# A change to a kernel

A Trainium2 kernel in raw Bass. Each change is traced through the code before it is run; then its result is given, and at the end why.

## The inputs

From the reference program:

~~~python
kernel_name = 'mk_cond_seq_d1_seqx_r2_a43de0'
~~~

The reference program's inputs, by name, type and shape:

~~~text
x: float32 [16, 512, 512]
cond_1024: float32 [16, 512]
mask_BxSxSx11_ik0: int32 [16, 512, 512, 11]
L0_cond_W_self: float32 [512, 1024]
L0_cond_b_self: float32 [512]
L0_cond_w_bias: float32 [11]
L0_cond_b_bias: float32 []
L0_cond_Wq: float32 [2, 512, 512]
L0_cond_bq: float32 [2, 512]
L0_cond_Wk: float32 [2, 512, 512]
L0_cond_bk: float32 [2, 512]
L0_cond_Wout: float32 [2, 16, 32, 512]
L0_cond_bout: float32 [2, 512]
~~~

## The kernel

This version passes the check below. Parts that the changes do not touch are left out, as marked.

~~~python
from contextlib import ExitStack
import concourse.bass as bass
import numpy as np
from concourse import mybir
F32 = mybir.dt.float32
F32R = mybir.dt.float32r
I32 = mybir.dt.int32
ALU = mybir.AluOpType
ACT = mybir.ActivationFunctionType
AX_X = mybir.AxisListType.X
P = 128
F = 512
FC = F // P
N = 512
T = N // P
M = 20
L = 11
H = 16
DH = F // H
D = 2
H4 = P // DH
HG = H // H4
GD = HG * D
BLK = H4 * M
S = GD * BLK
SH = S // 2
QG = HG * H4
MA = 16
MR = M - MA
WC = HG + 1
XL = 2
FL = 1
G2 = HG // 2
GU = FC * G2
LG = 3
# ... lines 36 to 39 left out
def build(nc, B, a, out):
    KV = B * M
    VB_ROWS = (P // M) * M
    v_chunks = [(r, min(VB_ROWS, KV - r)) for r in range(0, KV, VB_ROWS)]
    with ExitStack() as ctx:
        def sb(name, shape, dt=F32, stack=ctx):
            return stack.enter_context(nc.sbuf_tensor(name, shape, dt))
        def sem(name):
            return ctx.enter_context(nc.semaphore(name))
        gen = ctx.enter_context(nc.psum_tensor("gen", [P, 2, 512], F32))
        aff = ctx.enter_context(nc.psum_tensor("aff", [P, 2, 2, 512], F32))
        tp = ctx.enter_context(nc.psum_tensor("tp", [P, 2, 512], F32))
        w1h, w1l = sb("w1h", [P, FC, F], F32R), sb("w1l", [P, FC, F], F32R)
        wq = sb("wq", [P, HG, D, F])
        ident = sb("ident", [P, P])
        wb = sb("wb", [P, L + 1])
        qb = sb("qb", [P, FC, B])
        bself = sb("bself", [P, FC])
        nz = sb("nz", [P, N])
        vrc, pmask = sb("vrc", [P, DH]), sb("pmask", [P, HG])
        bosum = sb("bosum", [P, HG])
# ... lines 61 to 112 left out
        kh = pro["wself"][:].rearrange("p w c f -> p (w c f)")[:, 0:B * GD * M].rearrange("p (b g m) -> p b g m", b=B, g=GD)
        z1_flat = z1[:].rearrange("p t s -> p (t s)")[:, 0:FC * N]
        xn0 = z1_flat.rearrange("p (t f) -> p t f", t=T)
        vsb = z1_flat.rearrange("p (s h d g e) -> p s h d g e", s=2, h=H4, d=D, g=HG)
        sfh, sfl = sb("sfh", [P, FC, N], F32R), sb("sfl", [P, FC, N], F32R)
        sff = [sb("sff0", [P, FC, N])]
        gh, gl = sb("gh", [P, GB, FC, S], F32R), sb("gl", [P, GB, FC, S], F32R)
# ... lines 120 to 126 stand in the diff
        c_dram = nc.dram_tensor("c_scratch", (B, S), F32, kind="Internal").ap()
        v_dram = nc.dram_tensor("v_scratch", (H4 * D, B, M, HG * DH), F32, kind="Internal").ap()
        nz_dram = nc.dram_tensor("nz_scratch", (B, N), F32, kind="Internal").ap()
        s_small, s_late, s_q_in, s_w2, s_kvx = sem("small_in"), sem("small_late_in"), sem("q_in"), sem("w2_in"), sem("kvx_in")
        s_w1 = [sem("w1_in0"), sem("w1_in1"), sem("w1_in2"), sem("w1_in3")]
        s_wk = [sem("wk_in0"), sem("wk_in1"), sem("wk_in2"), sem("wk_in3")]
        s_wo, s_wq, s_id = sem("wo_in"), sem("wq_in"), sem("ident_in")
        s_zero, s_w1h, s_w1l, s_kvh, s_kvl = sem("zeroed"), sem("w1_high"), sem("w1_low"), sem("kvx_high"), sem("kvx_low")
        s_wkh, s_wkl, s_woh, s_wol = sem("wk_high"), sem("wk_low"), sem("wo_high"), sem("wo_low")
        s_onesr, s_one, s_q, s_qrow, s_qt, s_qb = (sem("ones_set"), sem("one_set"), sem("q_ready"), sem("q_rows"),
                                                    sem("q_transposed"), sem("qb_done"))
        s_kvs, s_kvq = sem("kv_sums"), sem("kv_query")
        s_sfk, s_sfkf, s_sfkh, s_sfkl = sem("kv_feat"), sem("kv_feat_full"), sem("kv_feat_high"), sem("kv_feat_low")
        s_kp, s_k, s_cp, s_c4 = sem("k_ready"), sem("k_done"), sem("bqk_ready"), sem("bqk_done")
        s_bqp, s_bqd, s_bh, s_bl = sem("bq_with_bself"), sem("bq_blocks"), sem("bqk_high"), sem("bqk_low")
# ... lines 142 to 148 stand in the diff
        s_xh, s_xl, s_xl1 = sem("x_high_done"), sem("x_low_done"), sem("x_low_done1")
        s_sf, s_sfq, s_sfh, s_sfl, s_sfl2 = (sem("sf_ready"), sem("sf_query_added"), sem("sf_high_done"), sem("sf_low_done"),
                                              sem("sf_low_done2"))
        s_bd = sem("k_blocks_done")
        s_g, s_gh, s_gl = sem("g_ready"), sem("g_high_done"), sem("g_low_done")
        s_aff, s_z, s_mx = sem("scores_ready"), sem("z_done"), sem("max_done")
        s_sub, s_exp, s_sum, s_rcp, s_wr, s_w = (sem("shifted"), sem("exp_done"), sem("sum_done"),
                                           sem("recip_done"), sem("rest_weights_done"), sem("weights_done"))
        s_tp, s_wt, s_wt3 = sem("transposed"), sem("wt_copied"), sem("last_wt_copied")
        s_vr, s_pv, s_u, s_relu, s_ya, s_y = (sem("v_rest_done"), sem("attn_ready"), sem("sum_sf_done"),
                                        sem("relu_done"), sem("x_added"), sem("out_done"))
        s_sub3, s_w3, s_bs, s_y3 = sem("last_shifted"), sem("last_weights_done"), sem("last_bosum_added"), sem("last_out_done")
        s_prod, s_vred, s_cond, s_neg, s_bx = (sem("label_prod"), sem("label_sum"), sem("cond_done"),
# ... lines 162 to 172 left out
        XP = 2
# ... lines 174 to 177 left out
        def g_bank(pair, u, r):
            return aff[:, u % G2, r, 0:sizes[pair] * SH // 2].rearrange("p (b g e) -> p b g e", b=sizes[pair], g=2)
        def key_bank(g):
            return (gen if g % 4 < 2 else tp)[:, g % 2, 0:KV]
        def pv_bank(b, h):
            if b == B - 1:
                return aff[:, h // 2, h % 2, :]
# ... lines 185 to 190 stand in the diff
            return (s_wt3, k // 2 + 1) if k % 2 else (s_wt, chunk(B - 1, k // 2 + 1))
# ... lines 192 to 200 stand in the diff
            if b < B - 1 and c == WC - 1:
                return gen[:, 0, :]
            if c == WC - 1:
                return tp[:, 1, :]
            return tp[:, c % 2, :]
# ... lines 206 to 209 left out
        def _(sp):
            def load_x(b):
                sp.dma_start(x[:].rearrange("p c n -> p (c n)"), a["x"][bass.ds(b, 1)].rearrange("o p c n -> p (o c n)")).then_inc(s_xin, 16)
            def load_rows(b, half):
                sp.dma_start(xn[:], a["xn"][bass.ds(b, 1), :, 2 * half:2 * half + 2].rearrange("o p t f -> p (o t) f")).then_inc(s_xnin, 16)
# ... lines 215 to 220 left out
            def load_mask(b):
                sp.dma_start(msk[:].rearrange("p t d m l -> p t (d m l)"),
                             a["mask"][bass.ds(b, 1)].rearrange("o t p e -> p (o t) e")).then_inc(s_mskin, 16)
# ... lines 224 to 254 left out
            load_mask(0)
            load_rows(1, 0)
            sp.wait_ge(s_xl, FC)
            load_x(1)
            sp.wait_ge(s_k, GD)
# ... lines 260 to 269 stand in the diff
            def store_values(c):
                r, nr = v_chunks[c]
# ... lines 272 to 276 left out
            sp.wait_ge(s_rsum, 3)
# ... lines 278 to 281 left out
            sp.wait_ge(s_neg, 3)
            load_mask(1)
            store_nonzero(1)
            load_rows(2, 0)
# ... lines 286 to 288 left out
            sp.wait_ge(s_neg, 6)
            load_mask(2)
# ... lines 291 to 313 stand in the diff
                    load_nonzero(b + 2)
# ... lines 315 to 332 stand in the diff
            def ones_product():
                nc.tensor.matmul(tp[:, 0, :].rearrange("p (a b) -> p a b", a=FC), ones_r[:], ones_r[:].unsqueeze(1).to_broadcast([P, FC, P]),
# ... lines 335 to 339 left out
            def query():
                pe.wait_ge(s_q_in, 16)
                pe.wait_ge(s_w2, 16)
                for c in range(FC):
                    mm = nc.tensor.matmul(gen[0:B, 0, :], qT[:, c, :], w2T[:, c, :], start=(c == 0), stop=(c == FC - 1))
                mm.then_inc(s_q, 1)
            def query_columns():
                pe.wait_ge(s_id, 16)
                pe.wait_ge(s_qrow, 1)
                for f in range(FC):
                    mm = nc.tensor.transpose(gen[:, 0, f * B:(f + 1) * B], qrow[:, f * P:(f + 1) * P], ident[0:B, 0:B])
                mm.then_inc(s_qt, 1)
            def key_self_feat():
                pe.wait_ge(s_onesr, 1)
                for c in range(FC):
                    pe.wait_ge(s_kvl, c + 1)
                    nc.tensor.matmul(gen[:, 1, 0:KV], ones_r[:], kvh[:, c, :], start=(c == 0), stop=False)
                    mm = nc.tensor.matmul(gen[:, 1, 0:KV], ones_r[:], kvl[:, c, :], start=False, stop=(c == FC - 1))
# ... lines 358 to 368 left out
                for f in range(FC):
                    for c in range(2, FC):
                        mm = sums(f, c)
                    mm.then_inc(s_sfk, 1)
            def keys():
# ... lines 374 to 380 left out
                for c in range(FC):
                    pe.wait_ge(s_wkl, c + 1)
                    for g in range(4):
                        cols = slice((g // D) * P, (g // D + 1) * P)
                        mm = nc.tensor.matmul(key_bank(g), wkl[:, c, g % D, cols], sfkvh[:, c, :], start=False, stop=(c == FC - 1))
                        if c == FC - 1:
                            mm.then_inc(s_kp, 1)
                for g in range(4, GD):
                    pe.wait_ge(s_k, g - 3)
                    cols = slice((g // D) * P, (g // D + 1) * P)
                    for c in range(FC):
                        mm = parts(key_bank(g), (wkh[:, c, g % D, cols], wkl[:, c, g % D, cols]),
                                   (sfkvh[:, c, :], sfkvl[:, c, :]), c == 0, c == FC - 1)
                    mm.then_inc(s_kp, 1)
            def bias_products():
                pe.wait_ge(s_bqd, 1)
                for g in range(GD):
                    pe.wait_ge(s_bl, g + 1)
                    nc.tensor.matmul(aff[0:D * QG, 0, 0, 0:KV], bqr[:, g, :], bh[:, g, :], start=(g == 0), stop=False)
                    mm = nc.tensor.matmul(aff[0:D * QG, 0, 0, 0:KV], bqr[:, g, :], bl[:, g, :], start=False, stop=(g == GD - 1))
                mm.then_inc(s_cp, 1)
            def values(c, d):
# ... lines 403 to 408 left out
                for f in range(FC):
                    if n == 0:
                        pe.wait_ge(s_wol, f + 1)
                    mm = parts(tp[0:nr, d, :], (sfkvh[:, f, r:r + nr], sfkvl[:, f, r:r + nr]), (woh[:, f, d, :], wol[:, f, d, :]),
                               f == 0, f == FC - 1)
                mm.then_inc(s_vp, 1)
# ... lines 415 to 419 left out
            def self_feat(n, f, between=None):
                if f >= 2:
                    pe.wait_ge(s_sfq, n * FC + (f - 1))
                elif n >= 2:
                    pe.wait_ge(s_u, (n - 2) * HG + (f + 1))
# ... lines 425 to 434 stand in the diff
                    if between is not None and c == KEYS[f]:
                        for k in range(G2):
                            key_products(between, G2 * f + k)
            def key_products(pair, u, first=False):
                f, k = u // G2, u % G2
# ... lines 440 to 443 left out
                if u >= 2:
                    pe.wait_ge(s_gl, pair * GU + (u - 1))
                for hg in (2 * k, 2 * k + 1):
                    for d in range(D):
                        for r in range(2):
                            rows = slice(r * P // 2, (r + 1) * P // 2)
                            bank = aff[:, k, r, 0:sizes[pair] * SH // 2].rearrange("p (b g h d m) -> p g d b h m", b=sizes[pair], g=2, h=2, d=D)
                            mm = nc.tensor.matmul(bank[:, hg % 2, d], wq[rows, hg, d, f * P:(f + 1) * P], bd[rows, hg * D + d, 0:sizes[pair]],
                                                  start=True, stop=True)
                mm.then_inc(s_g, 1)
            def last_scores(b, slot):
                t = T - 1
                pe.wait_ge(s_z, b * T + (t - 1))
                for half in range(2):
                    for f in range(FC):
                        sh, sl = sfh[:, f, t * P:(t + 1) * P], sfl[:, f, t * P:(t + 1) * P]
                        for i, (s, g) in enumerate(((sh, gh), (sh, gl), (sl, gh))):
                            mm = nc.tensor.matmul(aff[:, t % 2, half, 0:SH], s, g[:, b - starts[group(b)], f, half * SH:(half + 1) * SH],
# ... lines 462 to 472 stand in the diff
                            pe.wait_ge(s_sfl, b * FL + FL)
                        sh, sl = sfh[:, f, t * P:(t + 1) * P], sfl[:, f, t * P:(t + 1) * P]
                        for i, (s, g) in enumerate(((sh, gh), (sh, gl), (sl, gh))):
                            for half in range(2):
                                mm = nc.tensor.matmul(aff[:, t % 2, half, 0:SH], s, g[:, b - starts[group(b)], f, half * SH:(half + 1) * SH],
                                                      start=(f == 0 and i == 0), stop=(f == FC - 1 and i == 2))
                    mm.then_inc(s_aff, 1)
            def transposes(b, slot, c):
# ... lines 481 to 486 left out
                for t in range(T):
                    if c == 0:
                        pe.wait_ge(s_w, b * T + (t + 1))
                    mm = nc.tensor.transpose(wt_bank(b, c)[:, t * P:(t + 1) * P], zr[:, t, :] if c == 0 else z[slot][:, t, (c - 1) * P:c * P],
                                             ident[:])
                mm.then_inc(s_tp, 1)
            def last_transposes(b, slot, t):
                for c in LAST_ORDER[:WC - 1]:
# ... lines 495 to 505 left out
                    mm = nc.tensor.transpose(wt_bank(b, c)[:, t * P:(t + 1) * P], src, ident[:])
                    if t == T - 1:
                        mm.then_inc(s_tp, 1)
            def last_chunk(b, slot):
                pe.wait_ge(*last_wt(1))
                pe.wait_ge(s_w3, 2)
                for t in range(T):
                    src = z[slot if t < T - 1 else 1 - slot]
                    mm = nc.tensor.transpose(wt_bank(b, WC - 1)[:, t * P:(t + 1) * P], src[:, t, (WC - 2) * P:(WC - 1) * P], ident[:])
                mm.then_inc(s_tp, 1)
# ... lines 516 to 522 stand in the diff
                    pe.wait_ge(s_wt, chunk(b, WC))
                    pe.wait_ge(s_sfq, (b + 1) * FC + FC)
                else:
# ... lines 526 to 532 stand in the diff
                        pe.wait_ge(*last_wt(j + 1))
# ... lines 534 to 540 stand in the diff
            query()
            key_self_feat()
# ... lines 543 to 599 left out
        def _(act):
# ... lines 601 to 604 left out
            def row_sums(n, half, count):
                act.wait_ge(s_xnin, count)
                act.wait_ge(s_nzc, n)
                for t in range(2):
                    last = nc.scalar.activation(xn[:, t, :], xn[:, t, :], ACT.Copy, accum_out=rsum[:, 2 * half + t:2 * half + t + 1])
                last.then_inc(s_rsum, 1)
            def edge_terms(n):
                act.wait_ge(s_cond, n + 1)
                nc.scalar.activation(cond[:], cond[:], ACT.Relu).then_inc(s_neg, 1)
                act.wait_ge(s_neg, n * 3 + 1)
                nc.scalar.activation(cond[:], cond[:], ACT.Relu, scale=-1.0, bias=one[:, 0:1]).then_inc(s_neg, 1)
                act.wait_ge(s_neg, n * 3 + 2)
                nc.scalar.activation(prod[:, :, :, L], cond[:], ACT.Identity, scale=NEG, bias=wb[:, L:L + 1]).then_inc(s_neg, 1)
            def labels(n, some):
                for l in some:
                    last = nc.scalar.activation(prod[:, :, :, l], msk[:, :, :, :, l].rearrange("p t d m -> p t (d m)"), ACT.Copy, scale=wb[:, l:l + 1])
# ... lines 621 to 627 stand in the diff
                    r = slice(h * DH, (h + 1) * DH)
                    last = nc.scalar.activation(bd[r, :, 0:sizes[pair], h % 2, :], khc[r, 0:sizes[pair]].rearrange("p b g m -> p g b m"), ACT.Copy)
                last.then_inc(s_bd, 1)
            def evict_g(pair, u):
                act.wait_ge(s_g, pair * GU + (u + 1))
                for r in range(2):
                    hi = nc.scalar.activation(g_part(gh, pair, u, r), g_bank(pair, u, r), ACT.Copy)
# ... lines 635 to 652 stand in the diff
                if c == 0 and d == 0:
                    act.wait_ge(s_rsum, 2)
                if c >= 2 and d == 0:
                    act.wait_ge(s_vst[c - 2], 16)
                nc.scalar.activation(vsb[0:nr, c % 2, :, d], tp[0:nr, d, :].rearrange("p (g h e) -> p h g e", g=HG, h=H4), ACT.Copy).then_inc(s_vc, 1)
            act.wait_ge(s_kvx, 16)
            for c in range(FC):
                nc.scalar.activation(kvh[:, c], kvx[:, c], ACT.Copy).then_inc(s_kvh, 1)
            for c in range(FC):
                act.wait_ge(s_w1[c], 16)
                nc.scalar.activation(w1h[:, c], w1raw[:, c], ACT.Copy).then_inc(s_w1h, 1)
# ... lines 664 to 670 left out
            def key_feat_high(c):
                act.wait_ge(s_sfkf, c + 1)
                nc.scalar.activation(sfkvh[:, c, :], sfkv[:, c].rearrange("p b m -> p (b m)"), ACT.Identity,
                                     bias=bself[:, c:c + 1]).then_inc(s_sfkh, 1)
# ... lines 675 to 730 left out
            evict_g(0, 7)
            act.wait_ge(s_mskin, 32)
            act.wait_ge(s_vred, D)
            labels(1, range(0, L, LG))
            copy_values(2, 1)
            act.wait_ge(s_sf, FC)
# ... lines 737 to 797 stand in the diff
                evict_wt(b, 2)
# ... lines 799 to 812 stand in the diff
        @block.vector
        def _(dve):
            def row_sums(n, half, src, s_in, count):
                dve.wait_ge(s_in, count)
                nc.vector.tensor_reduce(rsum[:, 2 * half:2 * half + 2], src, AX_X, ALU.add).then_inc(s_rsum, 1)
            def nonzero(n, stored):
                dve.wait_ge(s_rsum, n * 2 + 2)
                if stored:
                    dve.wait_ge(s_nzst, n * 16)
                nc.vector.tensor_scalar(nzc[:], rsum[:], 0.0, None, ALU.not_equal).then_inc(s_nzc, 1)
# ... lines 823 to 834 stand in the diff
                for r in range(2):
                    lo = nc.vector.tensor_tensor(g_part(gl, pair, u, r), g_bank(pair, u, r), g_part(gh, pair, u, r).bitcast(F32), ALU.subtract)
# ... lines 837 to 843 stand in the diff
                nc.vector.tensor_tensor(zt, zt, mx[:, t, :].unsqueeze(2).to_broadcast([P, D * QG, M]), ALU.subtract).then_inc(s_sub3, 1)
            def last_normalise(b, slot, t):
                dve.wait_ge(s_rcp, b * T + (t + 1))
                for g in (slice(0, QG), slice(QG, D * QG)):
                    nc.vector.tensor_tensor(z[1 - slot][:, t, 0:HG * P].rearrange("p (g m) -> p g m", m=MA)[:, g],
                                            z[slot][:, t, :].rearrange("p (g m) -> p g m", m=M)[:, g, 0:MA],
# ... lines 850 to 859 stand in the diff
                    dve.wait_ge(s_neg, n * 3 + 3)
                nc.vector.tensor_reduce(bx[:, :, d, :], prod[:, :, d * M:(d + 1) * M], AX_X, ALU.add).then_inc(s_vred, 1)
            def label_mask(n):
                dve.wait_ge(s_mskin, n * 16 + 16)
                nc.vector.tensor_reduce(cond[:].rearrange("p t (d m) -> p t d m", d=D), msk[:], AX_X, ALU.add).then_inc(s_cond, 1)
            def shift(b, slot, t):
                dve.wait_ge(s_aff, b * T + (t + 1))
                dve.wait_ge(s_bx, b * T + (t + 1))
                zt = z[slot][:, t, :].rearrange("p (s e) -> p s e", s=2)
                nc.vector.tensor_tensor(zt, aff[:, t % 2, :, 0:SH], zt, ALU.add).then_inc(s_z, 1)
                dve.wait_ge(s_z, b * T + (t + 1))
                nc.vector.tensor_reduce(mx[:, t, :], z[slot][:, t, :].rearrange("p (g m) -> p g m", m=M), AX_X, ALU.max).then_inc(s_mx, 1)
# ... lines 872 to 879 left out
            def total(b, slot, t):
                dve.wait_ge(s_exp, b * T + (t + 1))
                nc.vector.tensor_reduce(rcp[:, t, :], z[slot][:, t, :].rearrange("p (g m) -> p g m", m=M), AX_X, ALU.add).then_inc(s_sum, 1)
                dve.wait_ge(s_sum, b * T + (t + 1))
                nc.vector.reciprocal(rcp[:, t, :], rcp[:, t, :]).then_inc(s_rcp, 1)
# ... lines 885 to 954 left out
            def bias_low(g):
                dve.wait_ge(s_bqp, g + 1)
                dve.wait_ge(s_bh, g + 1)
                nc.vector.scalar_tensor_tensor(bl[:, g, :].rearrange("p (b m) -> p b m", m=M), kh[:, :, g, :], bqp[:, g:g + 1],
                                               bh[:, g, :].bitcast(F32).rearrange("p (b m) -> p b m", m=M), ALU.mult, ALU.subtract).then_inc(s_bl, 1)
            for g in range(FC):
                bias_low(g)
            for g in range(FC, GD):
# ... lines 963 to 969 stand in the diff
            dve.wait_ge(s_nzc, 1)
            row_sums(1, 0, xn[:], s_xnin, 16)
            g_low(0, 0)
            g_low(0, 1)
            add_query(0, 0, 2)
            g_low(0, 2)
# ... lines 976 to 980 left out
            g_low(0, 4)
            g_low(0, 5)
            add_query(0, 0, 3)
            label_mask(1)
            dve.wait_ge(s_cst, 16)
# ... lines 986 to 1014 stand in the diff
                shift(n, other, 0)
                for j in range(HG):
                    add_sf(b, slot, j)
            def batch(b, slot, i, ahead):
                if b == 0:
# ... lines 1020 to 1031 stand in the diff
                    last_shift(b, slot, 0)
                    last_shift(b, slot, 1)
                    last_sub_max(b, slot, 3)
                    total(b, slot, 2)
                    total(b, slot, 3)
                    last_normalise(b, slot, 3)
                    for c in LAST_ORDER[1::2]:
                        last_evict_wt(c)
                    last_out(b, slot, 1)
                    last_out(b, slot, 2)
                    last_out(b, slot, 3)
# ... lines 1043 to 1072 stand in the diff
            batches(batch)
        @block.gpsimd
        def _(pool):
            def x_low(n, c):
                pool.wait_ge(s_xh, n * FC + (c + 1))
# ... lines 1078 to 1084 stand in the diff
                    bx[:, t].rearrange("p d m -> p (d m)").unsqueeze(1).to_broadcast([P, QG, D * M]), ALU.add).then_inc(s_bx, 1)
            def heads(v, t, m):
                return v[:, t, :].unsqueeze(2).to_broadcast([P, D * QG, m])
            def zt(slot, t):
                return z[slot][:, t, :].rearrange("p (g m) -> p g m", m=M)
            def sub_max(b, slot, t):
                pool.wait_ge(s_mx, b * T + (t + 1))
                nc.gpsimd.tensor_tensor(zt(slot, t), zt(slot, t), heads(mx, t, M), ALU.subtract).then_inc(s_sub, 1)
            def normalise_rest(b, slot, t):
                pool.wait_ge(s_rcp, b * T + (t + 1))
                nc.gpsimd.tensor_tensor(zr[:, t, :].rearrange("p (q m j) -> p q m j", m=MR, j=HG),
                                        z[slot][:, t, :].rearrange("p (j q m) -> p q m j", j=HG, m=M)[:, :, MA:, :],
                                        rcp[:, t, :].rearrange("p (j q) -> p q j", j=HG).unsqueeze(2).to_broadcast([P, H4 * D, MR, HG]),
                                        ALU.mult).then_inc(s_wr, 1)
            def normalise(b, slot, t):
                pool.wait_ge(s_wr, b * T + (t + 1))
                nc.gpsimd.tensor_tensor(z[slot][:, t, 0:HG * P].rearrange("p (g m) -> p g m", m=MA), zt(slot, t)[:, :, 0:MA],
                                        heads(rcp, t, MA), ALU.mult).then_inc(s_w, 1)
            def value_rest(b):
# ... lines 1104 to 1112 stand in the diff
                x_low(0, c)
            sf_low(0, 0, 0)
            sf_low(0, 0, 1)
            sf_low(0, 0, 2)
            pool.wait_ge(s_vred, D)
# ... lines 1118 to 1122 left out
            def batch(b, slot, i, ahead):
                n, other = b + 1, 1 - slot
                if b == 0:
                    sub_max(0, 0, 0)
                    bias(0, 0, 3)
                    x_low(1, 0)
                    sub_max(0, 0, 1)
                    normalise_rest(0, 0, 0)
                    x_low(1, 1)
# ... lines 1132 to 1146 stand in the diff
                normalise_rest(b, slot, 2)
                normalise(b, slot, 2)
# ... lines 1149 to 1156 stand in the diff
                    pool.wait_ge(s_vred, n * D + D)
                    pool.wait_ge(s_cin, n * 16 + 16)
# ... lines 1159 to 1168 stand in the diff
    import concourse.bacc as bacc
    from concourse.bass_utils import run_bass_kernel_spmd
    f32 = np.float32
    B = x.shape[0]
# ... lines 1173 to 1215 left out
~~~

## The check

Each version is built for the chip and then run in the instruction-level simulator with its race detector on. The run must end, and the outputs must be finite and agree with the reference within bounds. A version can fail by a data race, a semaphore race, a deadlock, NaN or inf, wrong values, a read of memory that it has not written, or a refusal by the build. The simulator fills memory that was never written with NaN and refuses most reads of bytes that still belong to an earlier tile.

## Change 1, to the kernel above

~~~diff
--- before.py
+++ after.py
@@ -120,7 +120,7 @@
         z = [sb("z0", [P, T, S]), z1]
         zr = sb("zr", [P, T, P])
         sff.append(sb("sff1", [P, FC, N]))
-        wt = sb("wt", [P, WC, N])
+        sff.append(sb("sff2", [P, FC, N]))
         va = sb("va", [P, HG, DH])
         vr = sb("vr", [P, HG, DH])
         kh_dram = nc.dram_tensor("kh_scratch", (P, B * GD * M), F32, kind="Internal").ap()
@@ -142,7 +142,8 @@
         s_vp, s_vc, s_bo = sem("v_ready"), sem("v_copied"), sem("bout_sum")
         s_cst, s_vst = sem("bqk_stored"), [sem("v_stored0"), sem("v_stored1"), sem("v_stored2")]
         s_xin = sem("x_in")
-        s_out = [sem("out_stored0"), sem("out_stored1")]
+        s_out = [sem("out_stored0"), sem("out_stored1"), sem("out_stored2")]
+        s_kst = [sem("kh_stored0"), sem("kh_stored1")]
         s_mskin, s_khin, s_cin, s_vin = sem("mask_in"), sem("kh_in"), sem("bqk_in"), sem("v_in")
         s_xn0, s_xnin, s_rsum, s_nzc, s_nzst, s_nzin = (sem("rows0_in"), sem("rows_in"), sem("row_sums"), sem("nonzero_rows"), sem("nonzero_stored"),
                                                  sem("nonzero_in"))
@@ -185,6 +186,8 @@
             return (gen if h < 2 else tp)[:, h % 2, :]
         def chunk(b, c):
             return b * WC + c
+        def wt(b, c):
+            return zr[:] if c == 0 else z[b % 2][:, :, (c - 1) * P:c * P]
         LAST_ORDER = (1, 2, 0, 3, 4)
         def last_wt(c):
             k = LAST_ORDER.index(c)
@@ -192,9 +195,11 @@
         def last_tp(c):
             return chunk(B - 1, LAST_ORDER.index(c) + 1)
         def x_lows(n, c):
-            if n < 2:
-                return n * FC + (min(c + 1, XP) if n == 1 else c + 1)
-            return (n - 1) * FC + XP + (c + 1)
+            if n == 0:
+                return s_xl, c + 1
+            if n == 1:
+                return (s_xl, FC + c + 1) if c < XP else (s_xl1, c + 1 - XP)
+            return (s_xl, FC + XP + (n - 2) * (FC - 1) + c + 1) if c < FC - 1 else (s_xl1, XP + n - 1)
         def wt_bank(b, c):
             if b == B - 1 and c in (2, 3):
                 return gen[:, c - 2, :]
@@ -260,10 +265,10 @@
             half = B * GD * M // 2
             for s in range(2):
                 sp.dma_start(kh_dram[:, s * half:(s + 1) * half],
-                             kh.rearrange("p b g m -> p (b g m)")[:, s * half:(s + 1) * half]).then_inc(s_out[s], 16)
+                             kh.rearrange("p b g m -> p (b g m)")[:, s * half:(s + 1) * half]).then_inc(s_kst[s], 16)
             store_nonzero(0)
             for s in range(2):
-                sp.wait_ge(s_out[s], 16)
+                sp.wait_ge(s_kst[s], 16)
             load_k(0)
             load_nonzero(0)
             v_rows = v_dram.rearrange("q b m e -> (b m) q e")
@@ -291,23 +296,31 @@
             for c in range(len(v_chunks)):
                 sp.wait_ge(s_vst[c], 16)
             load_v(0)
+            def store_out(b):
+                sp.wait_ge(s_ya, b * 16 + 16)
+                sp.dma_start(out[bass.ds(b, 1)].rearrange("o p c n -> p (o c n)"),
+                             sff[b % 3][:].rearrange("p c n -> p (c n)")).then_inc(s_out[b % 3], 16)
             def batch(b, slot, i, ahead):
                 if b in starts[:-1]:
                     sp.wait_ge(s_bd, group(b) + 1)
                     load_k(group(b) + 1)
-                if ahead == 2:
-                    sp.wait_ge(s_rsum, b * 2 + 5)
-                    load_rows(b + 2, 1)
                 if ahead >= 1:
                     sp.wait_ge(s_bx, b * T + T)
                     load_c(b + 1)
                 if ahead == 2:
-                    sp.wait_ge(s_xl, x_lows(b + 1, FC - 1))
+                    for c in (FC - 2, FC - 1):
+                        sp.wait_ge(*x_lows(b + 1, c))
                     if b == 0:
-                        sp.wait_ge(s_xl1, FC - XP)
+                        sp.wait_ge(*x_lows(1, XP - 1))
                     load_x(b + 2)
-                    sp.wait_ge(s_neg, b * 3 + 9)
-                    load_mask(b + 3)
+                    sp.wait_ge(s_rsum, b * 2 + 5)
+                    load_rows(b + 2, 1)
+                    if b > 0:
+                        sp.wait_ge(s_prod, (b + 2) * LG)
+                        load_mask(b + 2)
+                if b > 0:
+                    store_out(b - 1)
+                if ahead == 2:
                     store_nonzero(b + 2)
                     load_rows(b + 3, 0)
                     sp.wait_ge(s_sfq, b * FC + 2 * FC)
@@ -315,18 +328,16 @@
                 if ahead >= 1:
                     sp.wait_ge(s_pv, b * HG + HG)
                     load_v(b + 1)
-                    sp.wait_ge(s_ya, b * 16 + 16)
-                    sp.dma_start(out[bass.ds(b, 1)].rearrange("o p c n -> p (o c n)"),
-                                 sff[slot][:].rearrange("p c n -> p (c n)")).then_inc(s_out[slot], 16)
                 else:
                     for j in (1, 2, 0, 3):
                         if j == 0:
                             sp.wait_ge(s_y, 1)
                         else:
                             sp.wait_ge(s_y3, j)
-                        sp.dma_start(out[b, :, j], sff[slot][:, j, :]).then_inc(s_out[slot], 16)
-                    sp.wait_ge(s_out[0], (B // 2) * 16 + 16)
-                    sp.wait_ge(s_out[1], (B // 2 - 1) * 16 + HG * 16 + 16)
+                        sp.dma_start(out[b, :, j], sff[b % 3][:, j, :]).then_inc(s_out[b % 3], 16)
+                    for k in range(3):
+                        stored = len(range(k, B, 3))
+                        sp.wait_ge(s_out[k], (stored - 1 + HG if k == b % 3 else stored) * 16)
             batches(batch)
         @block.tensor
         def _(pe):
@@ -425,10 +436,7 @@
                 cols = slice(f * P, (f + 1) * P)
                 for c in range(FC):
                     if f == 0:
-                        if n == 1 and c >= XP:
-                            pe.wait_ge(s_xl1, c + 1 - XP)
-                        else:
-                            pe.wait_ge(s_xl, x_lows(n, c))
+                        pe.wait_ge(*x_lows(n, c))
                     mm = parts(gen[:, f % 2, :], (w1h[:, c, cols], w1l[:, c, cols]), (xh[:, c, :], xl[:, c, :]), c == 0, c == FC - 1)
                     if c == FC - 1:
                         mm.then_inc(s_sf, 1)
@@ -462,11 +470,12 @@
                                                   start=(f == 0 and i == 0), stop=(f == FC - 1 and i == 2))
                     mm.then_inc(s_aff, 1)
             def scores(b, slot, pair, tiles):
-                pe.wait_ge(s_gl, pair * GU + GU)
                 for t in tiles:
                     if b > 0 or t >= 2:
                         pe.wait_ge(s_z, b * T + (t - 1))
                     for f in range(FC):
+                        if t == 0:
+                            pe.wait_ge(s_gl, pair * GU + (f + 1) * G2)
                         if t == 0 and f < FC - FL:
                             pe.wait_ge(s_sfl2, b * (FC - FL) + (f + 1))
                         elif t == 0:
@@ -516,7 +525,7 @@
             def start_sum(b, slot, j):
                 pe.wait_ge(s_z, b * T + (T - 1 if j < 2 else T + j - 2))
                 pe.wait_ge(s_bs, j + 1)
-                nc.tensor.matmul(pv_bank(b, j), ident[:], sff[slot][:, j, :], start=True, stop=False)
+                nc.tensor.matmul(pv_bank(b, j), ident[:], sff[b % 3][:, j, :], start=True, stop=False)
             def attend_rest(b, slot):
                 pe.wait_ge(s_vr, b + 1)
                 if b < B - 1:
@@ -526,7 +535,7 @@
                     pe.wait_ge(*last_wt(0))
                 for h in range(H4):
                     r = slice(h * DH, (h + 1) * DH)
-                    nc.tensor.matmul(pv_bank(b, h), vr[r].rearrange("p j e -> p (j e)"), wt[r, 0, :], start=(b < B - 1), stop=False)
+                    nc.tensor.matmul(pv_bank(b, h), vr[r].rearrange("p j e -> p (j e)"), wt(b, 0)[r], start=(b < B - 1), stop=False)
             def attend(b, chunks):
                 if b == B - 1:
                     for j in chunks:
@@ -534,7 +543,7 @@
                 for h in range(H4):
                     r = slice(h * DH, (h + 1) * DH)
                     for j in chunks:
-                        mm = nc.tensor.matmul(pv_bank(b, h)[j * DH:(j + 1) * DH], va[r, j, :], wt[r, j + 1, :], start=False, stop=True)
+                        mm = nc.tensor.matmul(pv_bank(b, h)[j * DH:(j + 1) * DH], va[r, j, :], wt(b, j + 1)[r], start=False, stop=True)
                     if chunks[-1] == HG - 1:
                         mm.then_inc(s_pv, 1)
             warm()
@@ -621,7 +630,7 @@
                 last.then_inc(s_prod, 1)
             def sf_high(n, slot, f):
                 act.wait_ge(s_sfq, n * FC + (f + 1))
-                nc.scalar.activation(sfh[:, f, :], sff[slot][:, f, :], ACT.Copy).then_inc(s_sfh, 1)
+                nc.scalar.activation(sfh[:, f, :], sff[n % 3][:, f, :], ACT.Copy).then_inc(s_sfh, 1)
             def k_blocks(pair):
                 act.wait_ge(s_khin, pair * 16 + 16)
                 for h in range(H4):
@@ -635,18 +644,20 @@
                 hi.then_inc(s_gh, 1)
             def evict_wt(b, c):
                 act.wait_ge(s_tp, last_tp(c) if b == B - 1 else chunk(b, c + 1))
-                nc.scalar.activation(wt[:, c, :], wt_bank(b, c), ACT.Copy).then_inc(s_wt, 1)
+                if b == B - 1 and c == LAST_ORDER[0]:
+                    act.wait_ge(s_wr, b * T + T)
+                nc.scalar.activation(wt(b, c), wt_bank(b, c).rearrange("p (t q) -> p t q", t=T), ACT.Copy).then_inc(s_wt, 1)
             def relu(b, slot, j):
                 act.wait_ge(s_u, b * HG + (j + 1))
-                nc.scalar.activation(sff[slot][:, j, :], sff[slot][:, j, :], ACT.Relu, bias=bosum[:, j:j + 1]).then_inc(s_relu, 1)
+                nc.scalar.activation(sff[b % 3][:, j, :], sff[b % 3][:, j, :], ACT.Relu, bias=bosum[:, j:j + 1]).then_inc(s_relu, 1)
             def add_bosum(b, slot, j):
                 if j == 0:
                     act.wait_ge(s_sfl2, (b + 1) * (FC - FL))
                     act.wait_ge(s_sfl, (b + 1) * FL)
-                nc.scalar.activation(sff[slot][:, j, :], sff[slot][:, j, :], ACT.Identity, bias=bosum[:, j:j + 1]).then_inc(s_bs, 1)
+                nc.scalar.activation(sff[b % 3][:, j, :], sff[b % 3][:, j, :], ACT.Identity, bias=bosum[:, j:j + 1]).then_inc(s_bs, 1)
             def last_relu(b, slot, j):
                 act.wait_ge(s_pv, b * HG + (j + 1))
-                nc.scalar.activation(sff[slot][:, j, :], pv_bank(b, j), ACT.Relu).then_inc(s_relu, 1)
+                nc.scalar.activation(sff[b % 3][:, j, :], pv_bank(b, j), ACT.Relu).then_inc(s_relu, 1)
             def copy_values(c, d):
                 r, nr = v_chunks[c]
                 act.wait_ge(s_vp, c * D + d + 1)
@@ -737,61 +748,65 @@
             x_high(1)
             labels(1, range(1, L, LG))
             labels(1, range(2, L, LG))
+            def exponential(b, slot, t):
+                act.wait_ge(s_sub, b * T + (t + 1))
+                nc.scalar.activation(z[slot][:, t, :], z[slot][:, t, :], ACT.Exp).then_inc(s_exp, 1)
+            def next_labels(n, k):
+                if k == 0:
+                    act.wait_ge(s_mskin, n * 16 + 16)
+                    act.wait_ge(s_vred, n * D)
+                labels(n, range(k, L, LG))
             def batch(b, slot, i, ahead):
                 n, other = b + 1, 1 - slot
                 next_g, pair = next_group(b) is not None, next_group(b)
                 if b == 0:
-                    act.wait_ge(s_sub, 1)
-                    nc.scalar.activation(z[0][:, 0, :], z[0][:, 0, :], ACT.Exp).then_inc(s_exp, 1)
+                    exponential(0, 0, 0)
                     edge_terms(1)
                 if next_g:
                     k_blocks(pair)
-                if ahead == 2 and b > 0:
-                    act.wait_ge(s_mskin, b * 16 + 48)
-                    act.wait_ge(s_vred, b * D + 2 * D)
-                    labels(b + 2, range(0, L, LG))
+                elif ahead >= 1 and b > 0:
+                    next_labels(n, 0)
                 if ahead == 0:
                     for j in range(HG):
                         add_bosum(b, slot, j)
-                for t in range(1, T):
-                    if next_g and t == T - 1:
-                        evict_g(pair, 0)
-                        evict_g(pair, 1)
-                    if ahead == 0 and t == T - 1:
-                        act.wait_ge(s_sub3, 1)
-                    else:
-                        act.wait_ge(s_sub, b * T + (t + 1))
-                    nc.scalar.activation(z[slot][:, t, :], z[slot][:, t, :], ACT.Exp).then_inc(s_exp, 1)
-                    if ahead == 2 and b > 0 and t < LG:
-                        labels(b + 2, range(t, L, LG))
-                    if ahead == 2 and t == LG - 1:
-                        row_sums(b + 2, 0, b * 32 + 48)
-                if b == 0:
-                    act.wait_ge(s_mskin, 48)
-                    act.wait_ge(s_vred, 2 * D)
-                    labels(2, range(0, L, LG))
-                    sf_high(1, 1, 0)
-                    sf_high(1, 1, 1)
-                for f in range(FC - 1):
-                    if next_g and f >= 1:
-                        evict_g(pair, G2 * f)
-                        evict_g(pair, G2 * f + 1)
-                    if ahead >= 1 and b > 0:
-                        sf_high(n, other, f)
-                    if ahead == 2 and b > 0 and f == 1:
-                        edge_terms(b + 2)
+                exponential(b, slot, 1)
+                if ahead >= 1 and b > 0:
+                    next_labels(n, 0 if next_g else 1)
+                exponential(b, slot, 2)
+                if ahead == 2:
+                    row_sums(b + 2, 0, b * 32 + 48)
+                if ahead >= 1 and b > 0:
+                    next_labels(n, 1 if next_g else 2)
                 if ahead == 0:
+                    act.wait_ge(s_sub3, 1)
+                    nc.scalar.activation(z[slot][:, T - 1, :], z[slot][:, T - 1, :], ACT.Exp).then_inc(s_exp, 1)
                     for c in LAST_ORDER[::2]:
                         evict_wt(b, c)
                     last_relu(b, slot, 0)
                     return
+                exponential(b, slot, 3)
+                if next_g:
+                    evict_g(pair, 0)
+                    evict_g(pair, 1)
+                    sf_high(n, other, 0)
+                    if b > 0:
+                        next_labels(n, 2)
+                        edge_terms(n)
+                    sf_high(n, other, 1)
+                    evict_g(pair, 2)
+                    evict_g(pair, 3)
+                    sf_high(n, other, 2)
+                    evict_g(pair, 4)
+                    evict_g(pair, 5)
+                else:
+                    if b > 0:
+                        edge_terms(n)
+                    for f in range(FC - 1):
+                        sf_high(n, other, f)
+                evict_wt(b, 0)
+                evict_wt(b, 1)
                 if ahead == 2:
                     row_sums(b + 2, 1, b * 32 + 64)
-                evict_wt(b, 0)
-                evict_wt(b, 1)
-                if b == 0:
-                    labels(2, range(1, L, LG))
-                    sf_high(1, 1, 2)
                 if next_g:
                     evict_g(pair, GU - 2)
                     evict_g(pair, GU - 1)
@@ -799,14 +814,10 @@
                 sf_high(n, other, FC - 1)
                 evict_wt(b, 3)
                 evict_wt(b, 4)
-                if b == 0:
-                    labels(2, range(2, L, LG))
-                    edge_terms(2)
                 if ahead == 2:
                     act.wait_ge(s_sf, n * FC + FC)
                     x_high(n + 1)
-                act.wait_ge(s_sub, n * T + 1)
-                nc.scalar.activation(z[other][:, 0, :], z[other][:, 0, :], ACT.Exp).then_inc(s_exp, 1)
+                exponential(n, other, 0)
                 for j in range(HG):
                     relu(b, slot, j)
             batches(batch)
@@ -823,12 +834,14 @@
             def add_query(n, slot, f):
                 if f == 0:
                     dve.wait_ge(s_nzin, n * 16 + 16)
+                    if n >= 3:
+                        dve.wait_ge(s_out[n % 3], n // 3 * 16)
                 dve.wait_ge(s_sf, n * FC + (f + 1))
-                nc.vector.scalar_tensor_tensor(sff[slot][:, f, :], nz[:], qb[:, f, bass.ds(n, 1)], gen[:, f % 2, :],
+                nc.vector.scalar_tensor_tensor(sff[n % 3][:, f, :], nz[:], qb[:, f, bass.ds(n, 1)], gen[:, f % 2, :],
                                                ALU.mult, ALU.add).then_inc(s_sfq, 1)
             def sf_low(n, slot):
                 dve.wait_ge(s_sfh, n * FC + FC)
-                nc.vector.tensor_tensor(sfl[:, FC - 1, :], sff[slot][:, FC - 1, :], sfh[:, FC - 1, :].bitcast(F32),
+                nc.vector.tensor_tensor(sfl[:, FC - 1, :], sff[n % 3][:, FC - 1, :], sfh[:, FC - 1, :].bitcast(F32),
                                         ALU.subtract).then_inc(s_sfl, 1)
             def g_low(pair, u):
                 dve.wait_ge(s_gh, pair * GU + (u + 1))
@@ -837,7 +850,9 @@
                 lo.then_inc(s_gl, 1)
             def last_evict_wt(c):
                 dve.wait_ge(s_tp, last_tp(c))
-                nc.vector.tensor_copy(wt[:, c, :], wt_bank(B - 1, c)).then_inc(s_wt3, 1)
+                if c == LAST_ORDER[1]:
+                    dve.wait_ge(s_wr, B * T)
+                nc.vector.tensor_copy(wt(B - 1, c), wt_bank(B - 1, c).rearrange("p (t q) -> p t q", t=T)).then_inc(s_wt3, 1)
             def last_sub_max(b, slot, t):
                 dve.wait_ge(s_mx, b * T + T + 1)
                 zt = z[slot][:, t, :].rearrange("p (g m) -> p g m", m=M)
@@ -850,10 +865,10 @@
                                             rcp[:, t, g].unsqueeze(2).to_broadcast([P, QG, MA]), ALU.mult).then_inc(s_w3, 1)
             def last_out(b, slot, j):
                 dve.wait_ge(s_pv, b * HG + (j + 1))
-                nc.vector.scalar_tensor_tensor(sff[slot][:, j, :], pv_bank(b, j), 0.0, x[:, j, :], ALU.max, ALU.add).then_inc(s_y3, 1)
+                nc.vector.scalar_tensor_tensor(sff[b % 3][:, j, :], pv_bank(b, j), 0.0, x[:, j, :], ALU.max, ALU.add).then_inc(s_y3, 1)
             def add_sf(b, slot, j):
                 dve.wait_ge(s_pv, b * HG + (j + 1))
-                nc.vector.tensor_tensor(sff[slot][:, j, :], pv_bank(b, j), sff[slot][:, j, :], ALU.add).then_inc(s_u, 1)
+                nc.vector.tensor_tensor(sff[b % 3][:, j, :], pv_bank(b, j), sff[b % 3][:, j, :], ALU.add).then_inc(s_u, 1)
             def label_sum(n, d):
                 if d == 0:
                     dve.wait_ge(s_prod, n * LG + LG)
@@ -963,7 +978,7 @@
                 bias_low(g)
             dve.wait_ge(s_bo, 2)
             for h in range(2):
-                dve.wait_ge(s_out[h], 16)
+                dve.wait_ge(s_kst[h], 16)
             add_query(0, 0, 0)
             add_query(0, 0, 1)
             label_mask(0)
@@ -986,29 +1001,28 @@
             g_low(0, 6)
             g_low(0, 7)
             sf_low(0, 0)
-            def x_low(c):
-                dve.wait_ge(s_xh, FC + (c + 1))
+            def x_low(n, c):
+                dve.wait_ge(s_xh, n * FC + (c + 1))
                 nc.vector.tensor_tensor(xl[:, c, :], x[:, c, :], xh[:, c, :].bitcast(F32), ALU.subtract).then_inc(s_xl1, 1)
             def first_batch(b, slot):
                 n, other = b + 1, 1 - slot
                 shift(b, slot, 0)
-                x_low(XP)
+                x_low(n, XP)
                 shift(b, slot, 1)
-                x_low(XP + 1)
+                x_low(n, XP + 1)
                 total(b, slot, 0)
                 shift(b, slot, 2)
                 total(b, slot, 1)
                 shift(b, slot, 3)
+                add_query(n, other, 0)
+                total(b, slot, 2)
+                total(b, slot, 3)
                 dve.wait_ge(s_bx, T)
                 label_sum(n, 0)
                 label_sum(n, 1)
-                dve.wait_ge(s_out[other], 16)
-                add_query(n, other, 0)
-                total(b, slot, 2)
-                total(b, slot, 3)
                 add_query(n, other, 1)
+                add_query(n, other, 2)
                 label_mask(n + 1)
-                add_query(n, other, 2)
                 add_query(n, other, FC - 1)
                 sf_low(n, other)
                 nonzero(n + 1, True)
@@ -1020,12 +1034,10 @@
                     return first_batch(b, slot)
                 n, other = b + 1, 1 - slot
                 next_g, pair = next_group(b) is not None, next_group(b)
+                total(b, slot, 0)
+                shift(b, slot, 1)
                 if ahead >= 1:
-                    dve.wait_ge(s_bx, b * T + T)
-                    label_sum(n, 0)
-                    label_sum(n, 1)
-                shift(b, slot, 1)
-                total(b, slot, 0)
+                    x_low(n, FC - 1)
                 shift(b, slot, 2)
                 total(b, slot, 1)
                 if ahead == 0:
@@ -1043,30 +1055,30 @@
                     return
                 shift(b, slot, 3)
                 total(b, slot, 2)
-                dve.wait_ge(s_out[other], (i + slot) * 16 + 16)
                 add_query(n, other, 0)
+                total(b, slot, 3)
                 if next_g:
                     g_low(pair, 0)
                     g_low(pair, 1)
-                total(b, slot, 3)
                 add_query(n, other, 1)
-                if ahead == 2:
-                    label_mask(b + 2)
                 if next_g:
                     g_low(pair, 2)
                     g_low(pair, 3)
-                    add_query(n, other, 2)
+                add_query(n, other, 2)
+                dve.wait_ge(s_bx, b * T + T)
+                label_sum(n, 0)
+                label_sum(n, 1)
+                if next_g:
                     g_low(pair, 4)
                     g_low(pair, 5)
-                else:
-                    add_query(n, other, 2)
+                    g_low(pair, 6)
+                add_query(n, other, FC - 1)
+                if next_g:
+                    g_low(pair, 7)
+                sf_low(n, other)
                 if ahead == 2:
                     nonzero(b + 2, True)
-                if next_g:
-                    g_low(pair, 6)
-                    g_low(pair, 7)
-                add_query(n, other, FC - 1)
-                sf_low(n, other)
+                    label_mask(b + 2)
                 shift(n, other, 0)
                 for j in range(HG):
                     add_sf(b, slot, j)
@@ -1078,7 +1090,7 @@
                 nc.gpsimd.tensor_tensor(xl[:, c, :], x[:, c, :], xh[:, c, :].bitcast(F32), ALU.subtract).then_inc(s_xl, 1)
             def sf_low(n, slot, f):
                 pool.wait_ge(s_sfh, n * FC + (f + 1))
-                nc.gpsimd.tensor_tensor(sfl[:, f, :], sff[slot][:, f, :], sfh[:, f, :].bitcast(F32), ALU.subtract).then_inc(s_sfl2, 1)
+                nc.gpsimd.tensor_tensor(sfl[:, f, :], sff[n % 3][:, f, :], sfh[:, f, :].bitcast(F32), ALU.subtract).then_inc(s_sfl2, 1)
             def bias(n, slot, t):
                 nc.gpsimd.tensor_tensor(
                     z[slot][:, t, :].rearrange("p (q e) -> p q e", q=QG), cb[:].rearrange("p (q e) -> p q e", q=QG),
@@ -1104,9 +1116,9 @@
                 pool.wait_ge(s_vin, b * (16 * VD) + 16 * VD)
                 nc.gpsimd.tensor_tensor(vr[:], vrc[:].unsqueeze(1).to_broadcast([P, HG, DH]),
                                         pmask[:].unsqueeze(2).to_broadcast([P, HG, DH]), ALU.mult).then_inc(s_vr, 1)
-            def add_x(b, slot):
+            def add_x(b):
                 pool.wait_ge(s_relu, b * HG + HG)
-                nc.gpsimd.dma_start(sff[slot][:].rearrange("p c n -> p (c n)"), a["x"][bass.ds(b, 1)].rearrange("o p c n -> p (o c n)"),
+                nc.gpsimd.dma_start(sff[b % 3][:].rearrange("p c n -> p (c n)"), a["x"][bass.ds(b, 1)].rearrange("o p c n -> p (o c n)"),
                                     accum_op=ALU.add).then_inc(s_ya, 16)
             pool.wait_ge(s_wkl, FC)
             for c in range(FC):
@@ -1132,15 +1144,16 @@
                     normalise(b, slot, 0)
                 else:
                     if ahead >= 1:
-                        for c in range(FC):
-                            x_low(n, c)
-                    sub_max(b, slot, 1)
+                        x_low(n, 0)
+                        x_low(n, 1)
+                    pool.wait_ge(s_pv, b * HG)
                     normalise_rest(b, slot, 0)
                     normalise(b, slot, 0)
+                    sub_max(b, slot, 1)
+                    if ahead >= 1:
+                        x_low(n, 2)
                 sub_max(b, slot, 2)
                 normalise_rest(b, slot, 1)
-                if b > 0:
-                    value_rest(b)
                 normalise(b, slot, 1)
                 if ahead >= 1:
                     sub_max(b, slot, 3)
@@ -1149,8 +1162,9 @@
                 normalise_rest(b, slot, 3)
                 if ahead >= 1:
                     normalise(b, slot, 3)
-                if b == 0:
-                    value_rest(b)
+                value_rest(b)
+                if b > 0:
+                    add_x(b - 1)
                 if ahead >= 1:
                     for f in range(FC - FL):
                         sf_low(n, other, f)
@@ -1159,10 +1173,9 @@
                     for t in range(T):
                         bias(n, other, t)
                     sub_max(n, other, 0)
-                    add_x(b, slot)
                 else:
                     pool.wait_ge(s_relu, b * HG + 1)
-                    nc.gpsimd.tensor_tensor(sff[slot][:, 0, :], sff[slot][:, 0, :], x[:, 0, :], ALU.add).then_inc(s_y, 1)
+                    nc.gpsimd.tensor_tensor(sff[b % 3][:, 0, :], sff[b % 3][:, 0, :], x[:, 0, :], ALU.add).then_inc(s_y, 1)
             batches(batch)
 def kernel(x, cond_1024, mask_BxSxSx11_ik0, L0_cond_W_self, L0_cond_b_self, L0_cond_w_bias, L0_cond_b_bias,
            L0_cond_Wq, L0_cond_bq, L0_cond_Wk, L0_cond_bk, L0_cond_Wout, L0_cond_bout):
~~~

### Trace

**Step 1. Hunks in order.**
- Allocation: `wt` [P,5,512] goes and `sff2` [P,4,512] arrives, 2 KiB per partition smaller.
- Semaphores: `s_out[2]` and `s_kst` are added.
- Helpers: `wt(b, c)` aliases `zr` or z columns; `x_lows` returns a pair.
- SP: key stores count on `s_kst`; the mask load moves to b+2; `store_out(b-1)` is delayed by a batch; final waits cover three slots.
- PE: `self_feat` uses the pair; `scores` replaces its opening `s_gl` wait with one per f; attends read `wt(b, ·)`.
- ACT: evictions write into z and `zr`; labels move to batch n-1; `evict_g` is reordered.
- DVE: `s_out` wait in `add_query`; `x_low(n, 3)`; new orders of `g_low`, `label_sum` and `label_mask`.
- Pool: `s_pv` wait before `normalise_rest`, `x_low` 0 to 2, `add_x(b - 1)`.

**Step 2. Weights in place.** Can an eviction destroy a z column that a transpose still needs? F=512 gives HG=4, S=640, WC=5. `evict_wt(b, c)` for c=1 writes columns 0:128 of every t after `s_tp` reaches b*5+2, when all four transposes of that chunk have finished. Chunk 0 needs every `s_w`, so normalise has stopped reading 0:640. The next user of `zr` is `normalise_rest(b+1, 0)`, behind `pool.wait_ge(s_pv, b * HG)`; for b=1 that is 4, all attends of batch 0. `bias(2)` into z[0] follows the same wait. Closed.

**Step 3. Last batch.** `last_normalise` of t=3 reads z[slot] and writes z[1-slot]. Its second half reads columns 320:640, while chunks 1 and 2 evict into 0:256. `normalise_rest` of t=3 reads the whole row, and both evicting engines take `s_wr` ≥ B*T before their first in-place write. z[1-slot] holds the weights of B-2; DVE passed every `s_pv` of B-2 in `add_sf` first. The exact wait on chunk 3 lies in left-out lines.

**Step 4. Three feature slots.** `add_query(3)` waits `s_out[0]` ≥ 16, which is the store of batch 0; `add_query(4)` waits `s_out[1]` ≥ 16; n=6 needs 32, after batches 0 and 3. SP issues `store_out(n-3)` in batch n-2, and DVE waits in batch n-1, so no cycle appears. The last batch adds four stores, matching `stored - 1 + HG`. Sound.

**Step 5. x counts.** For n=1, s_xl gives 5 and 6 and s_xl1 gives 1 and 2. For n=2, s_xl gives 7, 8, 9 and s_xl1 gives 3. Pool issues two at batch 0 and then three per batch; DVE issues two and then one. The numbers agree.

**Step 6. Mask and cond.** `load_mask(b+2)` at b=1 waits s_prod 9, so labels 0, 1 and 2 have read mask 2. `label_mask(2)` ran in DVE's batch 0, before `x_low(2, 3)`, on which SP waits through s_xl1 = 3. cond is overwritten by `label_mask(b+2)` after `label_sum(b+1)`, whose `dve.wait_ge(s_neg, n * 3 + 3)` covers the edge terms. No gap there.

**Step 7. Cycles.** In a next_g batch DVE's `g_low(pair, 6)` needs `evict_g(pair, 6)`, behind `evict_wt(b, 1)` and `row_sums(b+2, 1)`. Those need total 3, issued earlier on DVE, and load_rows from SP, which needs x_low and `s_rsum`. `key_products(7)` needs s_gl of 6, from `g_low` 5, earlier than `g_low` 6. No printed cycle results.

**Step 8. The `scores` wait.** The removed line was `pe.wait_ge(s_gl, pair * GU + GU)`, with GU = 8. What did it protect besides the reads of gh and gl? `g_bank` is `aff[:, u % G2, r, ...]` with G2 = 2, so u=6 sits in aff[:, 0, 0] and aff[:, 0, 1]. Scores for t=0 write `aff[:, t % 2, half, 0:SH]`, the same two banks.

The new wait at f=0 is s_gl ≥ pair*8 + 2. The gh and gl data for f=0 come from u=0 and u=1, so the operands are ready. The first matmul has start=True and overwrites aff[:, 0, 0] on all 128 partitions.

**Step 9. Does something else hold that matmul?** `key_products(7)` waits s_gl ≥ 6, so only units 0 to 5 are known evacuated when PE leaves it. Unit 6 still has two readers: ACT's `evict_g` into gh and DVE's `g_low`, which reads `g_bank(pair, u)` again. Their completion shows as s_gl 7.

For b=0, t=0 the `s_z` wait is skipped. The remaining wait at f=0 is `s_sfl2` ≥ 1, from Pool's `sf_low(0, 0, 0)`, which needs only `sf_high` of chunk 0. DVE issues `add_query(0, 0, 3)`, `label_mask(1)` and a wait on s_cst before `g_low(0, 6)`, so that reader is late. At f=1 and f=2 the thresholds are 4 and 6; only f=3 asks for 8, after earlier matmuls have written the bank.

**Step 10. Later groups.** `attend_rest` waits `s_sfq` ≥ (b+1)*FC+FC, and `g_low(pair, 6)` precedes `add_query(n, other, FC - 1)`. If PE runs `attend_rest(b)` before scores(n), unit 6 is covered there; `shift(n)` ahead of `add_sf(b)` on DVE does not settle that order. For group 0, `g_low(0, 6)` comes after `add_query(0, 0, 3)`, so even a full s_sfq would not cover it. PE's prologue order is left out.

**Step 11. Consequence.** The Trainium skill's PSUM page says a TensorE write and a VectorE read of one bank and quadrant raise a collision, and that nothing arbitrates. An early write would also replace u=6 before its low part is taken.

**Step 12. Operands.** `wt(b, c)[r]` is [32,4,128] against a 512-column output; element counts agree and the dtype stays F32. Whether differing dimension splits are accepted is not shown. The shift of va and vr by 2 KiB depends on unseen prologue buffers.

**Step 13. Weighing.** The slot rotation, in-place weights, masks and counters hold. The unguarded spot is scores t=0 writing aff[:, 0] with s_gl at 2 while unit 6 is still to be read. Left-out PE lines might order it, but no printed wait does. The forecast is a PSUM data race at the first group, with altered scores behind it.

Verdict before the run: it fails with a data race (chance of passing: 27 in 100).

### Result

The version failed with a data race.

~~~text
PsumBankConflict: PSUM bank conflict (core 0): PE WRITE(aff) and the earlier Activation READ(aff) both use PSUM bank 2, partitions 0-31, and nothing orders them: the earlier instruction is Activation instruction #75 and engine PE is only synchronized with Activation instructions through #73.
Prior Instruction I-5013 : ACT Activation wait:S[g_ready]>=7 out=[dt.float32r@gh_set+1920:[[7680, 128], [2560, 2], [160, 2], [1, 80]]] in=[dt.float32@aff_set:[[2048, 128], [1, 320]], 0, 1, 0] func=ActivationFunctionType.Copy 
Current Instruction I-1086 :  PE Matmult wait:S[sf_low_done2]>=1 out=[dt.float32@aff_set:[[2048, 128], [1, 320]]] in=[dt.float32r@gh_set:[[7680, 128], [1, 320]], dt.float32r@sfh_set:[[2048, 128], [1, 128]]] start_tensor_calc=True stop_tensor_calc=False tile_size=(128, 128) tile_position=(0, 0) 
~~~

## Trying a fix

Steps 8 and 9 found this fault. The Activation read with `g_ready` >= 7, instruction #75, is unit 6's `evict_g`; the PE write waits only for `sf_low_done2` >= 1 after `s_gl` 2, and PE knows Activation only through #73. A repair can supply `s_gl` 7 before t=0.

~~~diff
--- before.py
+++ after.py
@@ -476,5 +476,5 @@
                     for f in range(FC):
                         if t == 0:
-                            pe.wait_ge(s_gl, pair * GU + (f + 1) * G2)
+                            pe.wait_ge(s_gl, pair * GU + max((f + 1) * G2, GU - 1))
                         if t == 0 and f < FC - FL:
                             pe.wait_ge(s_sfl2, b * (FC - FL) + (f + 1))
~~~

At f=0 the count is now 7, so `g_low` of unit 6 has finished, and it waited for `s_gh` 7; both readers of aff[:, 0] are done. At f=3 the count is 8, which frees aff[:, 1] before t=1. Every `g_low` of a group stands before the `shift` that reads the group's first t=0 scores, so no printed cycle arises. The main risk is a second fault among the aliased weights or reordered waits, hidden so far. Chance of passing: 69 in 100.

The patched version passed the check.

The pass confirms that `s_gl` 7 at f=0 orders both readers of unit 6 before the write. It does not test the change's other hunks one by one, and the patched version was not run on a chip. The patch cures the fault. It gives up the thresholds 2, 4 and 6 at f=0 to 2; of the staged wait only unit 7, awaited by 8 at f=3, still comes later.

## Why change 1 failed

Before the change, `pe.wait_ge(s_gl, pair * GU + GU)` at the top of `scores` guarded the operands and the banks together. A finished `g_low` frees a bank as well as supplying an operand, because it waits for `s_gh` and reads the bank itself.

The rule is in the Trainium skill's PSUM page: a TensorE write and a ScalarE read of one bank and quadrant at once raise `PSUM_COLLISION`, and the hardware does not arbitrate. A chip is exposed when the two overlap (not run).

The trace in hindsight. The trace's forecast of a PSUM data race at the first group was right. Steps 8 and 9 decided it. The message names only the ACT read; step 9 lists it beside the DVE read, while step 13 says only "unit 6 is still to be read".

Step 3 is loose where `normalise_rest` "reads the whole row": its slice `[:, :, MA:, :]` takes 4 of every 20 columns, spread over the row, so the wait on `s_wr` is still needed. Step 3 left chunk 3 to left-out lines, step 10 the prologue order and step 12 the buffer shift. The message settles step 10 for ACT's read in group 0: nothing orders it before the matmul. The pass of the patched version, which keeps the in-place weights, shows that the check accepts the operand splits and the layout that step 12 doubted.

To carry over. When one wait on a finished count is split into per-chunk thresholds, check whether the old wait also freed the PSUM banks that the consumer writes, and recount the threshold for the last reader of those banks as well as for the operands.
